# A change to a kernel

A Trainium2 kernel in raw Bass. Each change is traced through the code before it is run; then its result is given, and at the end why.

## The inputs

From the reference program:

~~~python
kernel_name = 'mk_recurrent_d4_jaxref_r8_ff26d2'
~~~

The reference program's inputs, by name, type and shape:

~~~text
L0_attn_x: float32 [2, 1024, 128]
L0_attn_Wq: float32 [128, 1024]
L0_attn_bq: float32 [1024]
L0_attn_Wk: float32 [128, 256]
L0_attn_bk: float32 [256]
L0_attn_Wv: float32 [128, 256]
L0_attn_bv: float32 [256]
L0_attn_Wo: float32 [1024, 128]
L0_attn_bo: float32 [128]
L0_ffn_Wr: float32 [128, 8]
L0_ffn_W1: float32 [8, 128, 512]
L0_ffn_b1: float32 [8, 512]
L0_ffn_W2: float32 [8, 512, 128]
L0_ffn_b2: float32 [8, 128]
L1_attn_W_K: float32 [16, 64, 128]
L1_attn_W_Q: float32 [16, 64, 128]
L1_attn_W_V: float32 [16, 64, 128]
L1_attn_W_O: float32 [128, 1024]
L1_ffn_Wr: float32 [128, 8]
L1_ffn_Wg: float32 [8, 128, 64]
L1_ffn_Wu: float32 [8, 128, 64]
L1_ffn_Wd: float32 [8, 64, 128]
L1_ffn_Sg: float32 [128, 128]
L1_ffn_Su: float32 [128, 128]
L1_ffn_Sd: float32 [128, 128]
L1_ffn_expert_bias: float32 [8]
L2_attn_w_qkv: float32 [128, 1536]
L2_attn_b_qkv: float32 [1536]
L2_attn_w_fc: float32 [512, 128]
L2_attn_b_fc: float32 [128]
L2_attn_gamma: float32 [128]
L2_attn_beta: float32 [128]
L2_ffn_w1_w: float32 [512, 128]
L2_ffn_w1_s: float32 [512]
L2_ffn_w2_w: float32 [512, 128]
L2_ffn_w2_s: float32 [512]
L2_ffn_h1_w: float32 [512, 512]
L2_ffn_h1_s: float32 [512]
L2_ffn_h2_w: float32 [512, 512]
L2_ffn_h2_s: float32 [512]
L2_ffn_w3_w: float32 [128, 512]
L2_ffn_w3_s: float32 [128]
L3_attn_Wq: float32 [128, 1024]
L3_attn_Wkv: float32 [128, 64]
L3_attn_null_kv: float32 [64]
L3_attn_Wout: float32 [1024, 128]
L3_ffn_Wr: float32 [128, 8]
L3_ffn_br: float32 [8]
L3_ffn_W1: float32 [8, 128, 512]
L3_ffn_b1: float32 [8, 512]
L3_ffn_W2: float32 [8, 512, 128]
L3_ffn_b2: float32 [8, 128]
~~~

## The kernel

This version passes the check below. Parts that the changes do not touch are left out, as marked.

~~~python
import numpy as np
import concourse.bass as bass
from concourse import mybir
from contextlib import ExitStack
F = mybir.dt.float32
FR = mybir.dt.float32r
BF = mybir.dt.bfloat16
U32 = mybir.dt.uint32
I32 = mybir.dt.int32
ALU = mybir.AluOpType
AF = mybir.ActivationFunctionType
X = mybir.AxisListType.X
# ... lines 13 to 21 left out
PIECES = {0: (("Wq", 0, 512, "wq"), ("Wq", 512, 512, "wq"), ("Wq_rot", 0, 512, "rq"), ("Wq_rot", 512, 512, "rq"),
# ... lines 23 to 31 left out
    def wait_ge(self, sem, count):
        if count > self.passed.get(sem.name, 0):
            self.eng.wait_ge(sem, count)
            self.passed[sem.name] = count
# ... lines 36 to 38 left out
    def mark(self, ins):
        ins.then_inc(self.sem, 1)
        self.n += 1
    def settle(self):
        self.stream.wait_ge(self.sem, self.n)
BANKS = {"xT": ("misc", 1), "rt_p": ("aux", 1), "rt_t": ("aux", 1), "rt_off": ("aux", 1), "rt_t2": ("aux", 1),
         "rt_rows": ("aux", 1), "bis": ("aux", 1), "bis_room": ("aux", 1), "bis_off": ("aux", 1),
         "q": ("aux", 1), "k": ("aux", 1), "max": ("aux", 1), "rows": ("aux", 1), "sn": ("aux", 1), "v": ("aux", 1),
         "score": ("score", 2), "pv0": ("pv", 1), "close": ("aux", 1), "out": ("aux", 1),
         "cols": ("tr", 1), "up": ("up", 1), "down": ("dn", 1),
# ... lines 49 to 55 stand in the diff
FAMILY = {k: "rt_v" for k in ("rt_w", "rt_sm", "rt_sm2", "rt_top", "rt_pn", "rt_scan", "rt_slot", "slots", "rt1_a", "rt1_b",
                              "rt3_a", "bis0", "bis_n", "bis_d", "bis_end", "bis_in", "bis_slot")}
FAMILY.update({"f2g": "f2t", "f2h": "f2t", "ln1": "ln", "aln1": "ln"})
class Order:
    def __init__(self):
        self.items, self.place, self.kinds, self.step = [], {}, {}, {}
        self.bank, self.turn, self.taken, self.fills, self.held = {}, {}, [0] * 8, [0] * 8, {}
    def add(self, *item):
        kind = item[0]
        self.kinds[kind] = self.kinds.get(kind, 0) + 1
        assert item not in self.place, item
        self.place[item] = self.kinds[kind]
        self.items.append(item)
        self.held = {b: until for b, until in self.held.items() if until != item}
        fam = FAMILY.get(kind)
        if kind == "f2h" and item[1]:
            fam = None
        if fam:
            self.kinds[fam] = self.step[item] = self.kinds.get(fam, 0) + 1
        name = kind if kind not in FIRST else kind + "0" if item[FIRST[kind]] == 0 else None
        if name in BANKS:
            pool, n = BANKS[name]
            if kind in ("q", "k") and item[1] == 0:
                n = 2
            got = []
            for _ in range(n):
                turn = self.turn.setdefault(pool, list(POOLS[pool]))
                b = next(x for x in turn if x not in self.held)
# ... lines 84 to 90 stand in the diff
            self.bank[item] = got
    def extend(self, items):
        for it in items:
            self.add(*it)
    def nth(self, *item):
        return self.place[item]
# ... lines 97 to 100 left out
def kv_of(L, h):
    return {0: h // 4, 1: h, 3: 0}[L]
# ... lines 103 to 137 stand in the diff
    od.add("kqz", L)
    if L == 3:
# ... lines 140 to 189 stand in the diff
    out = [[("rt_w", L)]] + [[("rt_p", L, g)] for g in range(4)]
# ... lines 191 to 199 left out
        return out
# ... lines 201 to 211 stand in the diff
    od.extend([("ew", L, 0), ("eld", L), ("xrows", L, 1), ("ew", L, 1), ("esplit", L, 0), ("xrows", L, 2), ("cols", L, 0), ("ew", L, 2)])
# ... lines 213 to 282 left out
        for it in att[:2]:
            od.extend(it)
        att = att[2:]
        for it in ffn[:1]:
# ... lines 287 to 300 left out
    od = Order()
# ... lines 302 to 326 left out
    od = whole_order()
# ... lines 328 to 330 left out
def memory(nc, ctx):
    uid = [0]
    def sb(stack, name, shape, dt=F):
        uid[0] += 1
        return stack.enter_context(nc.sbuf_tensor(f"{name}_{uid[0]}", shape, dt))
# ... lines 336 to 339 left out
    m.xh, m.xl = sb(ctx, "xh", [128, T]), sb(ctx, "xl", [128, T])
    m.ident = sb(ctx, "ident", [128, 128])
    m.maskQ = sb(ctx, "maskQ", [128, 512])
    m.ones = sb(ctx, "ones", [128, 64])
# ... lines 344 to 350 left out
    m.R, m.A, m.E = {}, {}, {}
# ... lines 352 to 365 left out
        r.S, r.kept, r.fidx, r.trash = (sb(stack, n, [128, NT, 2]) for n in ("S", "kept", "fidx", "trash"))
# ... lines 367 to 372 left out
        return r
# ... lines 374 to 380 stand in the diff
        if L == 0:
            a.rq = sb(stack, "rqh", [128, 1024]), sb(stack, "rql", [128, 1024])
            a.rk = sb(stack, "rkh", [128, 256]), sb(stack, "rkl", [128, 256])
# ... lines 384 to 390 stand in the diff
        a.wo = sb(stack, "wo", [128, 8, 128])
        a.qA, a.qB = ([sb(stack, f"q{n}{i}", [128, 512]) for i in range(6)] for n in "AB")
        a.kA, a.kB = ([sb(stack, f"k{n}{i}", [128, 1024]) for i in range(KV[L])] for n in "AB")
        a.vt = sb(stack, "vt", [128, 8, nv])
# ... lines 395 to 406 stand in the diff
    def experts(stack, L):
# ... lines 408 to 425 left out
        f.sel, f.selr = sb(stack, "sel", [8, 4, 128]), sb(stack, "selr", [8, 4, 128])
# ... lines 427 to 450 left out
    for L in (0, 1, 3):
# ... lines 452 to 465 left out
    m.bank = [ctx.enter_context(nc.psum_tensor(f"P{i}", [128, 512], F)) for i in range(8)]
    return m
def signals(nc, ctx):
    s = Box()
    def one(name):
        return ctx.enter_context(nc.semaphore(name))
    def some(name, n):
        return [one(f"{name}{i}") for i in range(n)]
    s.phase = one("phase")
    s.full, s.free = some("full", 8), some("free", 8)
# ... lines 476 to 495 stand in the diff
    s.f_in, s.u_in, s.t_in, s.a2_in, s.a2w_in, s.h_in = one("f_in"), some("u_in", 2), some("t_in", 2), one("a2_in"), some("a2w_in", 3), one("h_in")
    return s
class Plan:
    def __init__(self, od, s):
        self.od, self.s = od, s
        self.chunks = [(L, b, p, c) for L in ATT for b in range(2) for p in range(8) for c in range(2)]
        self.first = {L: min(i for i, ch in enumerate(self.chunks) if ch[0] == L) for L in ATT}
        self.rt = [it for it in od.items if it[0] in ("q", "k") and it[1] == 0]
        self.tiles = {L: [it for it in od.items if it[0] == "score" and it[1] == L] for L in ATT}
        self.parts = {it: i for L in ATT for i, it in enumerate(self.tiles[L])}
        self.heads, used = {}, [0] * 4
        self.k_act, self.k_vec, n, v = {}, {}, 0, 0
        for it in od.items:
            if it[0] == "k" and it[4] == 0:
                L, b, kp = it[1:4]
                for h in [2 * kp, 2 * kp + 1] if L != 3 else [0]:
                    slot = b if L == 3 else h % 4
                    self.heads[L, b, h] = slot, used[slot]
# ... lines 514 to 533 stand in the diff
    def filled(self, *item):
        b, _, f = self.od.bank[item][-1]
        return self.s.full[b], f
# ... lines 537 to 545 stand in the diff
    def q_slot(self, L, b, p, c):
# ... lines 547 to 553 stand in the diff
        return [2 * kp, 2 * kp + 1] if L != 3 else [0]
    def k_before(self, L, b, h):
        slot, use = self.heads[L, b, h]
        for (l, bb, hh), (sl, u) in self.heads.items():
# ... lines 558 to 560 left out
def tensor_program(nc, m, s, pl):
    od, P = pl.od, nc.tensor
    w = Stream(P)
    def mm(out, lhs, rhs, start, stop):
        return P.matmul(out, lhs, rhs, start=start, stop=stop)
    def mm3(out, lh, ll, rh, rl, start, stop):
        mm(out, lh.bitcast(FR), rh.bitcast(FR), start, False)
        mm(out, ll.bitcast(FR), rh.bitcast(FR), False, False)
        return mm(out, lh.bitcast(FR), rl.bitcast(FR), False, stop)
    def run(eng):
        phase = 0
        for item in od.items:
# ... lines 573 to 606 left out
            elif kind == "v":
# ... lines 608 to 614 left out
                mm3(ps[:, 0:wv], m.xh[:, rows], m.xl[:, rows], a.wv[0][:, o:o + wv], a.wv[1][:, o:o + wv], True, True).then_inc(s.full[b], 1)
            elif kind == "sn":
                a = m.A[3]
                w.wait_ge(s.null_v, 1)
# ... lines 619 to 640 stand in the diff
            elif kind == "rows":
# ... lines 642 to 649 stand in the diff
                wide = width(c, kt)
                ww = max(wide, 256)
                w.wait_ge(s.kqz, od.nth("kqz", L))
                if L == 0:
                    w.wait_ge(s.q_lo, od.nth("qlo", L, bb, p, c))
                else:
                    w.wait_ge(*pl.emptied("q", L, bb, p, c))
                for r in range(2):
# ... lines 658 to 672 stand in the diff
                    w.wait_ge(s.free[b], uses)
                    mm(st[:, 512 - ww:512], l1.bitcast(FR), a.qA[2 * slot + r][:, 512 - ww:512].bitcast(FR), True, False)
                    mm(st[:, 512 - ww:512], l2.bitcast(FR), a.qB[2 * slot + r][:, 512 - ww:512].bitcast(FR), False, True).then_inc(s.full[b], 1)
            elif kind == "pv":
# ... lines 677 to 682 left out
                for r in range(2):
                    hv = kv_of(L, 2 * p + r) * 64
                    if ("sel",) + k in od.place:
                        w.wait_ge(s.sel, od.nth("sel", *k))
# ... lines 687 to 713 stand in the diff
                t.then_inc(s.full[b], 1)
# ... lines 715 to 915 left out
def scalar_program(nc, m, s, pl):
    od, S = pl.od, nc.scalar
    w = Stream(S)
    own = Own(w, s.act)
    def run(eng):
        phase = 0
        for item in od.items:
# ... lines 923 to 946 left out
            elif kind == "xT":
# ... lines 948 to 950 left out
                if L == 2:
                    w.wait_ge(*pl.filled("f1u", g, 4))
                if L == 3:
                    w.wait_ge(*pl.filled("f2g", g, 3))
                    w.wait_ge(*pl.filled("a2v", g // 2, 3, 1))
# ... lines 956 to 967 stand in the diff
            elif kind == "qhi":
# ... lines 969 to 980 left out
            elif kind == "khi":
# ... lines 982 to 989 left out
                for r, h in enumerate(pl.key_heads(L, kp)):
                    old = pl.k_before(L, bb, h)
                    if old:
# ... lines 993 to 1001 stand in the diff
                w.wait_ge(s.full[b], f)
                if bb:
                    w.wait_ge(s.pv, od.nth("pv", L, 0, 7, 1, kts(L, 1)[-1]))
                S.copy(m.A[L].vt[:, n, o:o + wide], ps[:, 0:wide]).then_inc(s.free[b], 1)
            elif kind == "rows":
# ... lines 1007 to 1009 left out
                if i >= 2:
# ... lines 1011 to 1017 stand in the diff
                wide = width(c, kt)
                w.wait_ge(s.w_lo, od.nth("wsp", L, len(PIECES[L]) - 1))
                for r in range(2):
                    b, _, f = od.bank[item][r]
# ... lines 1022 to 1041 stand in the diff
                S.copy(m.wrh[:].bitcast(FR), m.R[L].wr[:]).then_inc(s.rt_wh, 1)
# ... lines 1043 to 1209 left out
def gpsimd_program(nc, m, s, pl, d, xgd, yd):
    od, G = pl.od, nc.gpsimd
    w = Stream(G)
    own = Own(w, s.pool)
    def run(eng):
        phase = 0
        for item in od.items:
# ... lines 1217 to 1230 left out
            elif kind == "sel":
# ... lines 1232 to 1234 left out
                eb, ek, _ = od.bank["score", L, bb, p, c, kt][1]
# ... lines 1236 to 1242 stand in the diff
                wide = width(c, kt)
                sl, old = slice(512 - wide, 512), pl.earlier(L, bb, p, c, 2)
                for r in range(2):
# ... lines 1246 to 1251 left out
                    if kt == 1:
# ... lines 1253 to 1256 left out
                        if wide < 512:
# ... lines 1258 to 1264 stand in the diff
                r = m.R[L]
# ... lines 1266 to 1289 left out
                                ALU.add).then_inc(s.resid, 1)
# ... lines 1291 to 1297 stand in the diff
    ov = out.rearrange("b (n p) d -> p (b n) d", p=128)
# ... lines 1299 to 1302 left out
    def run(eng):
        phase = 0
        for item in od.items:
# ... lines 1306 to 1354 left out
            elif kind == "qhi":
# ... lines 1356 to 1358 left out
                w.wait_ge(s.q_hi, 2 * n)
                Y.dma_start(a.qA[2 * slot + 1][0:64, :], a.qA[2 * slot + 1][64:128, :]).then_inc(s.q_dma[2 * slot + 1], 16)
            elif kind == "khi":
# ... lines 1362 to 1370 stand in the diff
                a, (slot, _) = m.A[L], pl.q_slot(*k)
                row = a.mrow[pl.chunk(*k) % 2]
                w.wait_ge(s.kqz, od.nth("kqz", L))
                w.wait_ge(*pl.emptied("rows", *k))
# ... lines 1375 to 1380 stand in the diff
                Y.dma_start(m.stage[i][:, 0:src.shape[1]], src).then_inc(s.early[i], 16)
# ... lines 1382 to 1453 left out
def vector_program(nc, m, s, pl):
    od, V = pl.od, nc.vector
    w = Stream(V)
    own = Own(w, s.vec)
    def chain(ins):
        own.mark(ins)
        own.settle()
# ... lines 1461 to 1467 left out
    def run(eng):
        phase = 0
        for item in od.items:
# ... lines 1471 to 1571 left out
            elif kind == "klo":
# ... lines 1573 to 1580 left out
                for r, h in enumerate(hs):
# ... lines 1582 to 1592 stand in the diff
                L, bb, n, o = k
# ... lines 1594 to 1599 left out
            elif kind == "max":
                L, bb, p, c, r, i, part = k
                n = pl.chunk(L, bb, p, c)
                wide = 128 * (i + 1) if part == c else 512
# ... lines 1604 to 1644 stand in the diff
                ld, y = a.rd
                b, _, _ = od.bank[("close",) + k][0]
                w.wait_ge(s.inv, od.nth("close", *k))
# ... lines 1648 to 1692 left out
            elif kind == "rt_top":
# ... lines 1694 to 1708 left out
                else:
                    w.wait_ge(s.rt_v, od.step["rt_top", L, 2])
                    chain(V.tensor_copy(r.ixf[:], r.ix8[:, :, 0:2]))
                    for kk in range(2):
                        ins = V.tensor_tensor(r.oh[:, :, kk, :], m.iota[:].unsqueeze(1).broadcast_to([128, NT, 8]),
# ... lines 1714 to 1873 left out
            elif kind == "comb":
# ... lines 1875 to 1877 left out
                for t in range(4):
                    n = 4 * g + t
                    w.wait_ge(s.c_act, 4 * od.nth(*item) - 3 + t)
                    ins = V.scalar_tensor_tensor(out=m.xf[:, n, :], in0=buf[:, t, :], scalar=m.wk[:, n, 1:2], in1=m.xf[:, n, :],
# ... lines 1882 to 1994 left out
def build_in(nc, d, out, od, ctx):
    m, s = memory(nc, ctx), signals(nc, ctx)
# ... lines 1997 to 2008 stand in the diff
    col = lambda v: c(v.reshape(-1, 128).T)
    rows = lambda v: c(np.broadcast_to(v.reshape(1, -1), (128, v.size)))
# ... lines 2011 to 2016 left out
    for L in (0, 3):
# ... lines 2018 to 2057 left out
    sel = np.zeros((8, 4, 128), np.float32)
# ... lines 2059 to 2061 left out
    inv = (np.float32(1.0) / np.float32(10000.0) ** (np.arange(0, 64, 2, dtype=np.float32) / np.float32(64))).astype(np.float32)
# ... lines 2063 to 2081 left out
~~~

## The check

Each version is built for the chip and then run in the instruction-level simulator with its race detector on. The run must end, and the outputs must be finite and agree with the reference within bounds. A version can fail by a data race, a semaphore race, a deadlock, NaN or inf, wrong values, a read of memory that it has not written, or a refusal by the build. The simulator fills memory that was never written with NaN and refuses most reads of bytes that still belong to an earlier tile.

## Change 1, to the kernel above

~~~diff
--- before.py
+++ after.py
@@ -49,7 +49,7 @@
          "f1g": ("f1", 1), "f1u": ("f1", 1), "f1w": ("f1", 1), "f1d": ("f1d", 1),
          "a2qk": ("big", 1), "a2v": ("big", 1), "a2s0": ("a2s", 1), "a2o": ("big", 1), "a2f0": ("a2f", 1),
          "f2g": ("f2", 2), "f2h": ("f2", 1), "f2d0": ("f2d", 1)}
-HELD = {"close": "div", "q": "qlo", "k": "klo"}
+HELD = {"close": "div",  "q": "qlo", "k": "klo"}
 FIRST = {"pv": 5, "a2s": 2, "a2f": 3, "f2d": 2}
 POOLS = {"aux": (4, 5, 6, 2), "score": (0, 1), "pv": (3, 7), "misc": (3, 7), "up": (0, 1, 2, 3), "dn": (4, 5), "tr": (6, 7),
          "f1": (0, 1, 2, 4, 5), "f1d": (6,), "big": (0, 1, 2), "a2s": (3,), "a2f": (7,), "f2": (4, 5), "f2d": (6,)}
@@ -84,7 +84,7 @@
                 turn.remove(b)
                 turn.append(b)
                 if kind in HELD and (kind == "close" or item[1] != 0):
-                    self.held[b] = (HELD[kind],) + item[1:]
+                    self.held[b] = ("dsum" if kind == "close" and item[1] == 3 else HELD[kind],) + item[1:]
                 self.fills[b] += kind != "pv"
                 got.append((b, self.taken[b], self.fills[b]))
                 self.taken[b] += 1
@@ -103,35 +103,21 @@
 def k_groups(L):
     return {0: ((0, 0), (1, 4)), 1: tuple((p, p) for p in range(8)), 3: ((0, 0),)}[L]
 def width(c, kt):
-    return 512 if kt == 8 else min(512, 512 * (c + 1) - 128 * kt)
+    return min(512, 512 * (c + 1) - 128 * kt)
 def kts(L, c):
-    return list(range(4 * c + 4)) + ([8] if L == 3 else [])
-def prepare(L, b, p):
-    lag = 0.025 if L == 0 else 0.0
-    kp = [g for g, at in k_groups(L) if at == p]
-    out = []
-    for c, at in enumerate((0.0, 0.32)):
-        out += [(at, ("q", L, b, p, c)), (at + 0.03 + lag, ("qhi", L, b, p, c)), (at + 0.045 + lag, ("qlo", L, b, p, c))]
-        if L == 0:
-            out.append((at + 0.02, ("radd", L, "q", b, p, c)))
-        if kp:
-            at += 0.03 if L != 0 else 0.08
-            out += [(at, ("k", L, b, kp[0], c)), (at + 0.03 + lag, ("khi", L, b, kp[0], c)), (at + 0.045 + lag, ("klo", L, b, kp[0], c))]
-            if L == 0:
-                out.append((at + 0.02, ("radd", L, "k", b, kp[0], c)))
-        at += 0.14 + lag
-        if c == 0:
-            units = [("max", L, b, p, 0, r, i, 0) for i in range(4) for r in range(2)]
-            end = at + 0.25
-            out.append((end + 0.06, ("rows", L, b, p, 0)))
-        else:
-            units = [("max", L, b, p, 1, r, i, part) for part in range(2) for i in range(4) for r in range(2)]
-            end = 1.0
-        out += [(at + (end - at) * (n // 2 * 2) / len(units), it) for n, it in enumerate(units)]
-    if L == 3:
-        out.append((1.02, ("mxc", L, b, p, 1)))
-    out.append((1.08, ("rows", L, b, p, 1)))
-    return sorted(out, key=lambda e: e[0])
+    return list(range(4 * c + 4))
+ROUNDS = ((0, 0), (0, 2), (1, 0), (1, 2), (1, 4), (1, 6))
+def project(L, kind, b, p, c):
+    out = [(kind, L, b, p, c)]
+    if L == 0:
+        out.append(("radd", L, kind, b, p, c))
+    return out + [(kind + "hi", L, b, p, c), (kind + "lo", L, b, p, c)]
+def row_items(L, b, p, c):
+    return ([("mxc", L, b, p, c), ("mxe", L, b, p, c)] if L == 3 else []) + [("rows", L, b, p, c)]
+def maxima(L, b, p):
+    first = [[("max", L, b, p, 0, r, i, 0) for i in h for r in range(2)] for h in ((0, 1), (2, 3))]
+    second = [[("max", L, b, p, 1, r, i, part) for i in h for r in range(2)] for part in range(2) for h in ((0, 1), (2, 3))]
+    return first + second
 def value_items(L, b):
     return [("v", L, b, n, o) for o in range(0, NV[L], 512) for n in range(8)]
 def attention_order(od, L, behind):
@@ -140,50 +126,90 @@
         od.add("null", L)
         od.add("sn", L)
     jobs = [(b, p) for b in range(2) for p in range(8)]
-    for _, it in prepare(L, 0, 0):
-        od.add(*it)
-    od.extend(value_items(L, 0))
     behind = list(behind)
-    pending, todo, waiting, slot = [], [], [], 0
-    def weigh(it):
-        od.add("pv", *it)
-        if it[4] == kts(L, it[3])[-1]:
-            pending.extend([(slot + 1, ("close",) + it[:4]), (slot + 2, ("div",) + it[:4]), (slot + 4, ("out",) + it[:4])])
+    def keys(j):
+        return [g for g, at in k_groups(L) if at == jobs[j][1]] if j < 16 else []
+    def side():
+        if behind:
+            od.extend(behind.pop(0))
+    b, p = jobs[0]
+    vals = value_items(L, b)
+    quarter = len(vals) // 4
+    for c in range(2):
+        od.extend(project(L, "q", b, p, c) + project(L, "k", b, keys(0)[0], c) + vals[:quarter])
+        del vals[:quarter]
+    groups = maxima(L, b, p)
+    od.extend(groups[0] + vals[:quarter] + groups[1] + vals[quarter:] + groups[2] + row_items(L, b, p, 0) + groups[3] + groups[4])
+    if L == 3:
+        od.add("nrd", L, b, p, 0)
+    od.extend(groups[5])
+    late = []
     for j, (b, p) in enumerate(jobs):
-        if j < 15:
-            todo = sorted(todo + [(j + at, it) for at, it in prepare(L, *jobs[j + 1])], key=lambda e: e[0])
-        steps = [(c, kt) for c in range(2) for kt in kts(L, c)]
-        cost = [0.8 + 2.0 * width(c, kt) / 512 for c, kt in steps]
-        if j and p == 0:
-            while waiting:
-                weigh(waiting.pop(0)[1])
-            od.extend(value_items(L, b))
-        for s, (c, kt) in enumerate(steps):
-            while c == 1 and kt == 0 and any(it[0] == "rows" and it[1:] == (L, b, p, 1) for _, it in todo):
-                od.add(*todo.pop(0)[1])
-            od.add("score", L, b, p, c, kt)
-            waiting.append((slot, (L, b, p, c, kt)))
-            for part in range(2):
-                now = j + (sum(cost[:s]) + cost[s] * (part + 1) / 2) / sum(cost)
-                while todo and todo[0][0] < now:
-                    od.add(*todo.pop(0)[1])
-                if j and behind:
-                    od.extend(behind.pop(0))
-                if not part:
-                    while waiting and slot - waiting[0][0] >= 2:
-                        weigh(waiting.pop(0)[1])
-                    if 4 * c <= kt < 8:
-                        od.add("sel", L, b, p, c, kt)
-                    for due in [x for x in pending if x[0] <= slot]:
-                        pending.remove(due)
-                        od.add(*due[1])
-            slot += 1
-        while todo and j < 15 and any(it[1] == L and it[0] in ("q", "max") or it[0] == "rows" and it[4] == 0 for _, it in todo):
-            od.add(*todo.pop(0)[1])
-    while waiting:
-        weigh(waiting.pop(0)[1])
-    for _, it in sorted(pending, key=lambda e: e[0]):
-        od.add(*it)
+        for r, (c, kt) in enumerate(ROUNDS):
+            nxt = jobs[j + 1] if j < 15 else None
+            after = []
+            def score(kt):
+                od.add("score", L, b, p, c, kt)
+                if kt >= 4 * c:
+                    od.add("sel", L, b, p, c, kt)
+                if kt:
+                    od.add("add", L, b, p, c, kt)
+            score(kt)
+            if j:
+                side()
+            if r == 0 and nxt:
+                od.extend(project(L, "q", *nxt, 0))
+                if keys(j + 1):
+                    pr = project(L, "k", nxt[0], keys(j + 1)[0], 0)
+                    od.extend(pr[:-2])
+                    after = pr[-2:]
+            if r == 1:
+                rows = row_items(L, b, p, 1)
+                od.extend(rows[:-1])
+                after = rows[-1:]
+                if j == 8:
+                    od.extend(value_items(L, 1))
+            if r == 2 and L == 3:
+                od.add("nrd", L, b, p, 1)
+            if r == 2 and nxt:
+                od.extend(project(L, "q", *nxt, 1))
+            if r == 3 and j:
+                od.add("out", L, *jobs[j - 1], 1)
+            if r == 4 and nxt:
+                if keys(j + 1):
+                    pr = project(L, "k", nxt[0], keys(j + 1)[0], 1)
+                    od.extend(pr[:-2])
+                    after = pr[-2:]
+                rows = row_items(L, *nxt, 0)
+                od.extend(rows[:-1])
+                after = after + rows[-1:]
+            if r == 5 and L == 3 and nxt:
+                od.add("nrd", L, *nxt, 0)
+            if r == 5:
+                od.add("out", L, b, p, 0)
+            if j:
+                side()
+            score(kt + 1)
+            od.extend(after)
+            if j:
+                side()
+            closed = (jobs[j - 1] + (1,)) if r == 1 and j else (b, p, 0) if r == 3 else None
+            if closed:
+                od.add("close", L, *closed)
+                if L == 3:
+                    od.add("dsum", L, *closed)
+            od.extend(late)
+            late = [("pv", L, b, p, c, kt), ("pv", L, b, p, c, kt + 1)]
+            if r == 0 and j:
+                od.extend(maxima(L, b, p)[5])
+            elif r and nxt:
+                od.extend(maxima(L, *nxt)[r - 1])
+            if closed:
+                od.add("div", L, *closed)
+            if j:
+                side()
+    od.extend(late)
+    od.extend([(k, L, 1, 7, 1) for k in ("close", "dsum", "div", "out") if L == 3 or k != "dsum"])
     for items in behind:
         od.extend(items)
 def router_order(L):
@@ -201,11 +227,11 @@
     if L == 3:
         out += [[("rt3_a", L)], [], [("rt_t", L, 0)], [], [("bis0", L)]]
         for bit in range(29, -1, -1):
-            out += [[("bis_n", L, bit)], [], [("bis", L, bit)], [], [("bis_d", L, bit)]]
+            out += [[("bis_n", L, bit)], [], [], [("bis", L, bit)], [], [("bis_d", L, bit)]]
         out += [[("bis_end", L)], [], [("bis_room", L)], [], [("bis_in", L)], [], [("bis_off", L)], [], [("bis_slot", L)], [],
                 [("rt_t2", L, 0)], [], [("slots", L)], []]
     for i in range(32):
-        out += [[("disp", L, i)], [], [], []]
+        out += [[("disp", L, i)], [], []]
     return out
 def expert_order(od, L):
     n, per = UNITS[L], UNITS[L] // 8
@@ -374,7 +400,7 @@
     def attention(stack, L):
         a = Box()
         nk, nv = NK[L], NV[L]
-        a.pr = [sb(stack, f"pr{i}", [128, 2, 512]) for i in range(5 if L == 3 else 4)]
+        a.pr = [sb(stack, f"pr{i}", [128, 2, 512]) for i in range(4)]
         a.wq = sb(stack, "wqh", [128, 1024]), sb(stack, "wql", [128, 1024])
         a.wk = sb(stack, "wkh", [128, nk]), sb(stack, "wkl", [128, nk])
         a.wv = a.wk if L == 3 else (sb(stack, "wvh", [128, nv]), sb(stack, "wvl", [128, nv]))
@@ -384,7 +410,6 @@
             a.cosT, a.sinT = sb(stack, "cosT", [128, 1024]), sb(stack, "sinT", [128, 1024])
             a.bcol, a.bv, a.bo = sb(stack, "bcol", [128, 20]), sb(stack, "bv", [128, 256]), sb(stack, "bo", [128, 128])
             a.rt = [[sb(stack, f"rt{i}{j}", [128, 512]) for j in range(2)] for i in range(3)]
-            a.khb = sb(stack, "khb", [128, 512])
         a.split = {"wq": a.wq, "wk": a.wk, "wv": a.wv}
         if L == 0:
             a.split.update(rq=a.rq, rk=a.rk)
@@ -395,12 +420,12 @@
         a.acc = [sb(stack, f"acc{i}", [128, 512]) for i in range(4)]
         a.z = [sb(stack, f"z{i}", [128, 512]) for i in range(2)]
         a.rd = [sb(stack, f"rd{i}", [128, 512]) for i in range(2)]
-        a.mx = [sb(stack, f"mx{i}", [128, 2, 2, 4]) for i in range(2)]
-        a.mrow = [sb(stack, f"mr{i}", [8, 128]) for i in range(2)]
+        a.mx = [sb(stack, f"mx{i}", [128, 40 if L == 3 else 16]) for i in range(2)]
+        a.mrow = [sb(stack, f"mr{i}", [40 if L == 3 else 8, 128]) for i in range(2)]
         if L == 3:
             a.nulr, a.ncol = sb(stack, "nulr", [128, 64]), sb(stack, "ncol", [128, 128])
-            a.nA, a.nB = sb(stack, "nA", [128, 128]), sb(stack, "nB", [128, 128])
-            a.vnul, a.one0 = sb(stack, "vnul", [128, 64]), sb(stack, "one0", [128, 64])
+            a.nr = [sb(stack, f"nr{i}", [128, 512]) for i in range(2)]
+            a.Ul, a.Ut = sb(stack, "Ul", [128, 16]), sb(stack, "Ut", [128, 16])
             a.U, a.Us, a.sn = sb(stack, "U", [128, 16]), sb(stack, "Us", [128, 16]), sb(stack, "sn", [128, NT, 16])
             a.tmpu = sb(stack, "tmpu", [128, 16, 64])
         return a
@@ -476,20 +501,21 @@
     s.pv = one("pv")
     s.vec = one("vec_step")
     s.const, s.w_lo, s.eps, s.shift, s.xn_v = one("const"), one("w_lo"), one("eps"), one("shift"), one("xn_v")
-    s.k_lo, s.q_lo, s.mxc = one("k_lo"), one("q_lo"), one("mxc")
+    s.k_lo, s.q_lo, s.mxc, s.z3 = one("k_lo"), one("q_lo"), one("mxc"), one("z3")
+    s.mxe, s.n_out, s.n_in = one("mxe"), one("n_out"), some("n_in", 2)
     s.null_v, s.rt_v, s.rt_id, s.xup, s.comb = one("null_v"), one("rt_v"), one("rt_id"), one("xup"), one("comb")
     s.e_lo, s.e_to, s.f1_lo, s.f2_hs, s.f2_lo = one("e_lo"), one("e_to"), one("f1_lo"), one("f2_hs"), one("f2_lo")
     s.a2_lo, s.a2_sub, s.a2_att = one("a2_lo"), one("a2_sub"), one("a2_att")
     s.act = one("act_step")
     s.w_hi, s.root, s.xn_a, s.x_hi = one("w_hi"), one("root"), one("xn_a"), one("x_hi")
-    s.q_hi, s.k_hi, s.inv, s.null_a = one("q_hi"), one("k_hi"), one("inv"), one("null_a")
+    s.q_hi, s.k_hi, s.inv = one("q_hi"), one("k_hi"), one("inv")
     s.rt_wh, s.rt_exp, s.xs, s.c_act, s.silu = one("rt_wh"), one("rt_exp"), one("xs"), one("c_act"), one("silu")
     s.e_hi, s.e_x, s.f1_hi, s.f2_hi, s.f2_act, s.a2_hi, s.a2_exp = (
         one("e_hi"), one("e_x"), one("f1_hi"), one("f2_hi"), one("f2_act"), one("a2_hi"), one("a2_exp"))
     s.pool, s.kqz, s.radd, s.sel, s.acc, s.ab0, s.resid = one("pool_step"), one("kqz"), one("radd"), one("sel"), one("acc"), one("ab0"), one("resid")
     s.x_in, s.const_in, s.rt_in, s.a_in, s.w_raw = some("x_in", 4), one("const_in"), one("rt_in"), one("a_in"), some("w_raw", 7)
     s.zx, s.zy = {0: one("zx0"), 3: one("zx3")}, {0: one("zy0"), 3: one("zy3")}
-    s.q_dma, s.k_dma = some("q_dma", 6), [some(f"k_dma{i}_", 2) for i in range(4)]
+    s.q_dma, s.k_dma = some("q_dma", 6), {i: some(f"k_dma{i}_", 2) for i in (0, 2)}
     s.disp, s.x_rows0, s.x_rows = some("disp", 2), one("x_rows0"), some("x_rows_", 4)
     s.early, s.e_in, s.w1_in, s.w2_in, s.y_out = some("early", 2), one("e_in"), some("w1_in", 3), some("w2_in", 5), some("y_out", 4)
     s.rows_in, s.out = some("rows_in", 4), some("out", 4)
@@ -514,20 +540,15 @@
                     used[slot] += 1
             if it[0] == "khi":
                 self.k_act[it[1:]] = n
-                n += {0: 3, 1: 2, 3: 1}[it[1]]
+                n += {0: 4, 1: 3, 3: 2}[it[1]]
             if it[0] == "klo":
                 self.k_vec[it[1:]] = v
                 v += {0: 2, 1: 1, 3: 0}[it[1]]
-        self.merged, n = {}, 0
-        for it in od.items:
-            if it[0] == "mxc":
-                n += 1
-                self.merged[it[1:]] = n
         self.adds, n = {}, 0
         for it in od.items:
-            if it[0] == "pv" and 0 < it[5] < 8:
+            if it[0] == "add":
                 n += 2
-                self.adds[it] = n
+                self.adds[it[1:]] = n
     def emptied(self, *item):
         b, k, _ = self.od.bank[item][-1]
         return self.s.free[b], k + 1
@@ -537,9 +558,18 @@
     def chunk(self, L, b, p, c):
         return chunk_no(L, b, p, c)
     def largest(self, L, b, p, c):
-        if (L, b, p, c) in self.merged:
-            return self.s.mxc, self.merged[L, b, p, c]
+        if L == 3:
+            return self.s.mxe, self.od.nth("mxe", L, b, p, c)
         return self.emptied("max", L, b, p, c, 1, 3, c)
+    def weighed(self, L, b, p, c):
+        if L == 3:
+            return self.s.z3, self.od.nth("div", L, b, p, c) - self.od.nth("div", 3, 0, 0, 0) + 1
+        return self.emptied("pv", L, b, p, c, 0)
+    def key_copies(self, L, b, p, r, part):
+        h = kv_of(L, 2 * p + r)
+        kp = h // 2 if L != 3 else 0
+        at = h - self.key_heads(L, kp)[0]
+        return self.k_act[L, b, kp, part] + {0: 2 * at + 1 + r, 1: 1 + 2 * r, 3: 1 + r}[L]
     def earlier(self, L, b, p, c, n):
         i = chunk_no(L, b, p, c) - n
         return self.chunks[i] if i >= self.first[L] else None
@@ -547,7 +577,7 @@
         i = chunk_no(L, b, p, c)
         return i % 3, i // 3
     def tile_slot(self, L, b, p, c, kt):
-        n = 5 if L == 3 else 4
+        n = 4
         i = self.parts["score", L, b, p, c, kt]
         return i % n, self.tiles[L][i - n][1:] if i >= n else None
     def key_heads(self, L, kp):
@@ -619,22 +649,18 @@
                 w.wait_ge(*pl.emptied("xT", 3, 3))
                 w.wait_ge(s.free[b], uses)
                 for n in range(NT):
-                    t = mm(ps[:, n * 16:n * 16 + 16], m.xh[:, n * 128:n * 128 + 128].bitcast(FR), a.U[:].bitcast(FR), True, True)
+                    sl = slice(n * 128, n * 128 + 128)
+                    t = mm3(ps[:, n * 16:n * 16 + 16], m.xh[:, sl], m.xl[:, sl], a.U[:], a.Ul[:], True, True)
                 t.then_inc(s.full[b], 1)
             elif kind == "max":
                 L, bb, p, c, r, i, part = k
                 a, (slot, _) = m.A[L], pl.q_slot(L, bb, p, c)
                 h = kv_of(L, 2 * p + r)
-                ks, kuse = pl.heads[L, bb, h]
-                rows, keys = slice(64 * r, 64 * r + 64), (a.kA, a.kB)[r][ks]
+                rows, keys = slice(64 * r, 64 * r + 64), (a.kA, a.kB)[r][pl.heads[L, bb, h][0]]
                 wide = 128 * (i + 1) if part == c else 512
                 ww = max(wide, 256)
                 w.wait_ge(s.q_hi, 2 * od.nth("qhi", L, bb, p, c) - 1 + r)
-                if r == 0:
-                    kp = h // 2 if L != 3 else 0
-                    w.wait_ge(s.k_hi, pl.k_act[L, bb, kp, part] + 1 + (h - pl.key_heads(L, kp)[0]))
-                else:
-                    w.wait_ge(s.k_dma[ks][part], 16 * kuse + 16)
+                w.wait_ge(s.k_hi, pl.key_copies(L, bb, p, r, part))
                 w.wait_ge(s.free[b], uses)
                 mm(ps[:, 0:ww], a.qA[2 * slot + r][rows, i * 128:i * 128 + 128].bitcast(FR),
                    keys[rows, part * 512:part * 512 + ww].bitcast(FR), True, True).then_inc(s.full[b], 1)
@@ -642,8 +668,8 @@
                 L, bb, p, c = k
                 w.wait_ge(*pl.largest(*k))
                 w.wait_ge(s.free[b], uses)
-                mx = m.A[L].mx[pl.chunk(*k) % 2]
-                P.transpose(ps[0:8, 0:128], mx[:, 0].rearrange("p r i -> p (r i)"), m.ident[:]).then_inc(s.full[b], 1)
+                cols = 40 if L == 3 else 8
+                P.transpose(ps[0:cols, 0:128], m.A[L].mx[pl.chunk(*k) % 2][:, 0:cols], m.ident[:]).then_inc(s.full[b], 1)
             elif kind == "score":
                 L, bb, p, c, kt = k
                 a, (slot, use) = m.A[L], pl.q_slot(L, bb, p, c)
@@ -658,15 +684,14 @@
                     h = kv_of(L, 2 * p + r)
                     ks, kuse = pl.heads[L, bb, h]
                     kp = h // 2 if L != 3 else 0
-                    if kt < 8:
-                        l1, l2 = a.kA[ks][:, kt * 128:kt * 128 + 128], a.kB[ks][:, kt * 128:kt * 128 + 128]
-                        if L == 0:
-                            w.wait_ge(s.k_lo, pl.k_vec[L, bb, kp, kt // 4] + 2)
-                        else:
-                            w.wait_ge(*pl.emptied("k", L, bb, kp, kt // 4))
-                        w.wait_ge(s.k_dma[ks][kt // 4], 16 * kuse + 16)
+                    l1, l2 = a.kA[ks][:, kt * 128:kt * 128 + 128], a.kB[ks][:, kt * 128:kt * 128 + 128]
+                    if L == 0:
+                        w.wait_ge(s.k_lo, pl.k_vec[L, bb, kp, kt // 4] + 2)
                     else:
-                        l1, l2 = a.nA[:], a.nB[:]
+                        w.wait_ge(*pl.emptied("k", L, bb, kp, kt // 4))
+                    w.wait_ge(s.k_hi, pl.k_act[L, bb, kp, kt // 4] + {0: 4, 1: 3, 3: 2}[L])
+                    if L == 1 and r == 0:
+                        w.wait_ge(s.k_dma[ks][kt // 4], 16 * (kuse - pl.heads[1, 0, ks][1]) + 16)
                     b, uses, _ = od.bank[item][r]
                     st = m.bank[b]
                     w.wait_ge(s.q_dma[2 * slot + r], 32 * use + 32)
@@ -687,27 +712,23 @@
                     else:
                         eb, ek, _ = od.bank["score", L, bb, p, c, kt][r]
                         w.wait_ge(s.free[eb], ek + 1)
-                    t = mm(m.bank[b][64 * r:64 * r + 64, 512 - wide:512], a.vt[:, kt, hv:hv + 64] if kt < 8 else a.vnul[:],
+                    t = mm(m.bank[b][64 * r:64 * r + 64, 512 - wide:512], a.vt[:, kt, hv:hv + 64],
                            a.pr[slot][:, r, 512 - wide:512], kt == 0, kt == kts(L, c)[-1])
                 t.then_inc(s.pv, 1)
             elif kind == "close":
                 L, bb, p, c = k
                 a = m.A[L]
-                w.wait_ge(s.acc, pl.adds[("pv",) + k + (4 * c + 3,)])
+                w.wait_ge(s.acc, pl.adds[k + (4 * c + 3,)])
                 w.wait_ge(s.free[b], uses)
                 for r in range(2):
-                    t = mm(ps[64 * r:64 * r + 64, :], m.ones[:], a.acc[2 * (pl.chunk(*k) % 2) + r][:], True, L != 3)
-                if L == 3:
-                    slot, _ = pl.tile_slot(L, bb, p, c, 8)
-                    for r in range(2):
-                        t = mm(ps[64 * r:64 * r + 64, :], a.one0[:], a.pr[slot][:, r, :], False, True)
+                    t = mm(ps[64 * r:64 * r + 64, :], m.ones[:], a.acc[2 * (pl.chunk(*k) % 2) + r][:], True, True)
                 t.then_inc(s.full[b], 1)
             elif kind == "out":
                 L, bb, p, c = k
                 a = m.A[L]
                 z = a.z[pl.chunk(*k) % 2]
                 w.wait_ge(s.a_in, {0: 16 * 6, 1: 16 * 7, 3: 16 * 10}[L])
-                w.wait_ge(*pl.emptied("pv", L, bb, p, c, 0))
+                w.wait_ge(*pl.weighed(*k))
                 w.wait_ge(s.free[b], uses)
                 for n in range(4):
                     t = mm(ps[:, n * 128:n * 128 + 128], z[:, n * 128:n * 128 + 128], a.wo[:, p, :], True, True)
@@ -956,12 +977,6 @@
                 S.copy(m.xh[:, sl].bitcast(FR), ps[:]).then_inc(s.x_hi, 1)
             elif kind == "kqz":
                 S.preload_act_table_set("natural_log_exp_and_others")
-            elif kind == "null":
-                a = m.A[3]
-                w.wait_ge(s.a_in, 16 * 10)
-                own.mark(S.copy(a.nA[:].bitcast(FR), a.ncol[:]))
-                own.settle()
-                S.copy(a.nB[:].bitcast(FR), a.nA[:]).then_inc(s.null_a, 1)
             elif kind == "sn":
                 w.wait_ge(s.full[b], f)
                 S.copy(m.A[3].sn[:].rearrange("p n h -> p (n h)"), ps[:, 0:256]).then_inc(s.free[b], 1)
@@ -993,9 +1008,8 @@
                         w.wait_ge(*pl.filled(*old))
                     slot = pl.heads[L, bb, h][0]
                     S.copy(a.kA[slot][0:64, cs].bitcast(FR), src[64 * r:64 * r + 64, :]).then_inc(s.k_hi, 1)
-                    if L == 0 and r == 1:
-                        w.wait_ge(s.k_lo, pl.k_vec[k])
-                        S.copy(a.khb[64:128, :].bitcast(FR), src[64:128, :]).then_inc(s.k_hi, 1)
+                    if L != 1 or r == 1:
+                        S.copy(a.kB[slot][64:128, cs].bitcast(FR), src[64 * r:64 * r + 64, :]).then_inc(s.k_hi, 1)
             elif kind == "v" and k[0] != 0:
                 L, bb, n, o = k
                 wide = min(512, NV[L] - o)
@@ -1011,7 +1025,16 @@
                     slot, use = (i - 2) % 3, (i - 2) // 3
                     for r in range(2):
                         w.wait_ge(s.q_dma[2 * slot + r], 32 * use + 32)
-                S.mul(m.A[L].mrow[i % 2][:], ps[0:8, 0:128], -1.0).then_inc(s.free[b], 1)
+                row = m.A[L].mrow[i % 2]
+                if L == 3:
+                    if i - 2 >= pl.first[3]:
+                        w.wait_ge(s.n_out, 16 * od.nth("rows", *pl.chunks[i - 2]) - 16 * (od.nth("rows", 3, 0, 0, 0) - 1))
+                    S.copy(row[32:40, :], ps[32:40, 0:128])
+                S.mul(row[0:8, :], ps[0:8, 0:128], -1.0).then_inc(s.free[b], 1)
+            elif kind == "mxe":
+                mx = m.A[3].mx[pl.chunk(*k) % 2]
+                w.wait_ge(s.mxc, od.nth("mxc", *k))
+                S.activation(mx[:, 32:40], mx[:, 16:24], AF.Exp, scale=0.125).then_inc(s.mxe, 1)
             elif kind == "score":
                 L, bb, p, c, kt = k
                 a, (slot, old) = m.A[L], pl.tile_slot(*k)
@@ -1022,20 +1045,22 @@
                     w.wait_ge(s.full[b], f)
                     if old:
                         w.wait_ge(s.pv, od.nth("pv", *old))
-                        if old[4] == 8:
-                            w.wait_ge(*pl.filled("close", *old[:4]))
-                        else:
-                            w.wait_ge(s.acc, pl.adds[("pv",) + old[:4] + (max(old[4], 1),)])
+                        w.wait_ge(s.acc, pl.adds[old[:4] + (max(old[4], 1),)])
                     S.activation(a.pr[slot][:, r, 512 - wide:512], m.bank[b][:, 512 - wide:512], AF.Exp, scale=0.125).then_inc(s.free[b], 1)
-            elif kind == "close":
+            elif kind == "close" and k[0] != 3 or kind == "div" and k[0] == 3:
                 L, bb, p, c = k
                 a, old = m.A[L], pl.earlier(*k, 1)
-                w.wait_ge(s.full[b], f)
+                if L == 3:
+                    w.wait_ge(*pl.emptied("close", *k))
+                    src = a.rd[0]
+                else:
+                    w.wait_ge(s.full[b], f)
+                    src = ps
                 if old:
-                    w.wait_ge(*pl.emptied("pv", *old, 0))
-                own.mark(S.activation(a.rd[0][:], ps[:], AF.Ln))
+                    w.wait_ge(*pl.weighed(*old))
+                own.mark(S.activation(a.rd[1][:], src[:], AF.Ln))
                 own.settle()
-                S.activation(a.rd[1][:], a.rd[0][:], AF.Exp, scale=-1.0).then_inc(s.inv, 1)
+                S.activation(a.rd[1][:], a.rd[1][:], AF.Exp, scale=-1.0).then_inc(s.inv, 1)
             elif kind == "rt_w":
                 L, = k
                 w.wait_ge(s.rt_in, {0: 16 * 5, 1: 16 * 7, 3: 16 * 13}[L])
@@ -1236,7 +1261,7 @@
                 w.wait_ge(s.free[eb], ek + 1)
                 tile = m.A[L].pr[slot][:, :, o:o + 128]
                 G.affine_select(tile, tile, [[0, 2], [1, 128]], ALU.is_ge, 0.0, 0, -1).then_inc(s.sel, 1)
-            elif kind == "pv" and 0 < k[4] < 8:
+            elif kind == "add":
                 L, bb, p, c, kt = k
                 a, (slot, _) = m.A[L], pl.tile_slot(*k)
                 first, _ = pl.tile_slot(L, bb, p, c, 0)
@@ -1258,7 +1283,7 @@
                             G.tensor_copy(acc[:, 0:512 - wide], p0[:, 0:512 - wide])
                         G.tensor_tensor(acc[:, sl], p0[:, sl], pt[:, sl], ALU.add).then_inc(s.acc, 1)
                     else:
-                        w.wait_ge(s.acc, pl.adds[item] - 3 + r)
+                        w.wait_ge(s.acc, pl.adds[k] - 3 + r)
                         G.tensor_tensor(acc[:, sl], acc[:, sl], pt[:, sl], ALU.add).then_inc(s.acc, 1)
             elif kind == "disp":
                 L, i = k
@@ -1291,7 +1316,7 @@
     return run
 def y_count(L, u):
     return 48 * (u // 4 + 1 + (0 if L == 0 else 4))
-def sync_program(nc, m, s, pl, d, out, xgd, yd):
+def sync_program(nc, m, s, pl, d, out, xgd, yd, nd):
     od, Y = pl.od, nc.sync
     w = Stream(Y)
     xv = d["x"].rearrange("b (n p) d -> p (b n) d", p=128)
@@ -1362,9 +1387,9 @@
                 L, bb, kp, c = k
                 a, cs = m.A[L], slice(c * 512, c * 512 + 512)
                 w.wait_ge(s.kqz, od.nth("kqz", L))
-                for r, h in enumerate(pl.key_heads(L, kp)):
-                    slot = pl.heads[L, bb, h][0]
-                    w.wait_ge(s.k_hi, pl.k_act[k] + r + 1)
+                if L == 1:
+                    slot = pl.heads[L, bb, 2 * kp][0]
+                    w.wait_ge(s.k_hi, pl.k_act[k] + 1)
                     Y.dma_start(a.kB[slot][64:128, cs], a.kA[slot][0:64, cs]).then_inc(s.k_dma[slot][c], 16)
             elif kind == "rows":
                 L, bb, p, c = k
@@ -1375,6 +1400,17 @@
                 for r in range(2):
                     Y.dma_start(a.qB[2 * slot + r][0:1, :].rearrange("o (i n) -> o i n", n=128),
                                 row[4 * r:4 * r + 4, :]).then_inc(s.q_dma[2 * slot + r], 16)
+                if L == 3:
+                    Y.dma_start(nd[pl.chunk(*k) - pl.first[3]], row[32:40, :]).then_inc(s.n_out, 16)
+            elif kind == "nrd":
+                L, bb, p, c = k
+                i, old = pl.chunk(*k) - pl.first[3], pl.earlier(*k, 2)
+                w.wait_ge(s.n_out, 16 * od.nth("rows", *k) - 16 * (od.nth("rows", 3, 0, 0, 0) - 1))
+                if old:
+                    w.wait_ge(*pl.emptied("pv", *old, 0))
+                for r in range(2):
+                    src = nd[i, 4 * r:4 * r + 4, :].rearrange("i n -> (i n)").unsqueeze(0).broadcast_to([64, 512])
+                    Y.dma_start(m.A[3].nr[i % 2][64 * r:64 * r + 64, :], src).then_inc(s.n_in[i % 2], 16)
             elif kind == "early":
                 L, i = k
                 src = (d["L1_G"][:, 0:512], d["L1_G"][:, 512:640])[i] if L == 1 else d[f"L{L}_W1"][i]
@@ -1582,11 +1618,11 @@
                     slot = pl.heads[L, bb, h][0]
                     done = s.k_lo if L == 0 or r < len(hs) - 1 else s.free[b]
                     if L == 0 and r == 1:
-                        w.wait_ge(s.k_hi, n + 3)
-                        V.tensor_tensor(a.kA[slot][64:128, cs].bitcast(FR), src[64:128, :], a.khb[64:128, :],
+                        w.wait_ge(s.k_hi, n + 4)
+                        V.tensor_tensor(a.kA[slot][64:128, cs].bitcast(FR), src[64:128, :], a.kB[slot][64:128, cs],
                                         ALU.subtract).then_inc(done, 1)
                     else:
-                        w.wait_ge(s.k_hi, n + 1 + r)
+                        w.wait_ge(s.k_hi, n + {0: 1, 1: 3, 3: 2}[L])
                         V.tensor_tensor(a.kA[slot][64:128, cs].bitcast(FR), src[64 * r:64 * r + 64, :], a.kA[slot][0:64, cs],
                                         ALU.subtract).then_inc(done, 1)
             elif kind == "v" and k[0] == 0:
@@ -1604,41 +1640,61 @@
                 w.wait_ge(s.full[b], f)
                 if n >= 2:
                     w.wait_ge(*pl.filled("rows", *pl.chunks[n - 2]))
-                mx = m.A[L].mx[n % 2]
+                mx, j = m.A[L].mx[n % 2], 4 * r + i
                 if part < c:
-                    V.reduce_max(mx[:, 1, r, i:i + 1], ps[:, 0:wide], X).then_inc(s.free[b], 1)
+                    V.reduce_max(mx[:, 8 + j:9 + j], ps[:, 0:wide], X).then_inc(s.free[b], 1)
                     continue
-                if L == 3:
-                    w.wait_ge(*pl.emptied("sn", 3))
-                    least = m.A[3].sn[:, bb * 8 + 4 * c + i, 2 * p + r:2 * p + r + 1]
-                elif c:
+                if c:
                     w.wait_ge(*pl.emptied("max", L, bb, p, c, r, i, 0))
-                    least = mx[:, 1, r, i:i + 1]
+                    least = mx[:, 8 + j:9 + j]
                 else:
                     least = -3e38
                 V.tensor_tensor_reduce(ps[:, 0:wide], ps[:, 0:wide], m.maskQ[:, 512 - wide:512], 1.0, least, ALU.add, ALU.max,
-                                       mx[:, 0, r, i:i + 1]).then_inc(s.free[b], 1)
+                                       mx[:, j:j + 1]).then_inc(s.free[b], 1)
             elif kind == "mxc":
                 L, bb, p, c = k
-                mx = m.A[L].mx[pl.chunk(*k) % 2]
+                mx = m.A[3].mx[pl.chunk(*k) % 2]
+                big, dif = (mx[:, o:o + 8].rearrange("p (h n) -> p h n", h=2) for o in (0, 16))
+                null = m.A[3].sn[:, bb * 8 + 4 * c:bb * 8 + 4 * c + 4, 2 * p:2 * p + 2].rearrange("p n h -> p h n")
                 w.wait_ge(*pl.emptied("max", L, bb, p, c, 1, 3, c))
-                V.tensor_tensor(mx[:, 0], mx[:, 0], mx[:, 1], ALU.max).then_inc(s.mxc, 1)
+                w.wait_ge(*pl.emptied("sn", 3))
+                chain(V.tensor_tensor(big, big, null, ALU.max))
+                V.tensor_tensor(dif, null, big, ALU.subtract).then_inc(s.mxc, 1)
             elif kind == "null":
                 a = m.A[3]
+                for t in a.mx:
+                    own.mark(V.memset(t[:], 0.0))
                 w.wait_ge(s.a_in, 16 * 10)
-                w.wait_ge(s.null_a, 1)
-                V.tensor_tensor(a.nA[64:128, :].bitcast(FR), a.ncol[64:128, :], a.nA[64:128, :], ALU.subtract)
-                chain(V.memset(a.nB[0:64, :], 0.0))
-                V.memset(a.nB[0:1, :], 1.0)
-                V.memset(a.vnul[:], 0.0)
-                chain(V.memset(a.one0[:], 0.0))
-                V.memset(a.one0[0:1, :], 1.0)
-                V.tensor_copy(a.vnul[0:1, :], a.nulr[0:1, :])
                 w.wait_ge(s.w_hi, od.nth("wsp", 3, 1))
-                chain(V.tensor_tensor(a.tmpu[:], a.wq[0][:].rearrange("p (h j) -> p h j", j=64),
-                                      a.nulr[:].unsqueeze(1).broadcast_to([128, 16, 64]), ALU.mult))
-                chain(V.reduce_sum(a.Us[:], a.tmpu[:], X))
-                V.tensor_copy(a.U[:].bitcast(FR), a.Us[:]).then_inc(s.null_v, 1)
+                w.wait_ge(s.w_lo, od.nth("wsp", 3, 1))
+                for half, to in zip(a.wq, (a.Us, a.Ut)):
+                    chain(V.tensor_tensor(a.tmpu[:], half[:].rearrange("p (h j) -> p h j", j=64),
+                                          a.nulr[:].unsqueeze(1).broadcast_to([128, 16, 64]), ALU.mult))
+                    chain(V.reduce_sum(to[:], a.tmpu[:], X))
+                chain(V.tensor_tensor(a.Us[:], a.Us[:], a.Ut[:], ALU.add))
+                chain(V.tensor_copy(a.U[:].bitcast(FR), a.Us[:]))
+                V.tensor_tensor(a.Ul[:].bitcast(FR), a.Us[:], a.U[:], ALU.subtract).then_inc(s.null_v, 1)
+            elif kind == "dsum":
+                L, bb, p, c = k
+                a, i, old = m.A[3], pl.chunk(*k) - pl.first[3], pl.earlier(*k, 2)
+                b, _, f = od.bank[("close",) + k][0]
+                w.wait_ge(s.full[b], f)
+                w.wait_ge(s.n_in[i % 2], 32 * (i // 2 + 1))
+                V.tensor_tensor(a.rd[0][:], m.bank[b][:], a.nr[i % 2][:], ALU.add).then_inc(s.free[b], 1)
+                b, _, _ = od.bank["pv", L, bb, p, c, 0][0]
+                w.wait_ge(s.pv, od.nth("pv", L, bb, p, c, kts(L, c)[-1]))
+                if old:
+                    w.wait_ge(*pl.filled("out", *old))
+                V.scalar_tensor_tensor(out=a.z[i % 2][:], in0=a.nr[i % 2][:], scalar=a.ncol[:, 0:1], in1=m.bank[b][:],
+                                       op0=ALU.mult, op1=ALU.add).then_inc(s.free[b], 1)
+            elif kind == "div" and k[0] == 3:
+                a = m.A[3]
+                z, (ld, y) = a.z[pl.chunk(*k) % 2], a.rd
+                w.wait_ge(s.inv, od.nth("close", *k))
+                w.wait_ge(*pl.emptied("pv", *k, 0))
+                chain(V.scalar_tensor_tensor(out=ld[:], in0=ld[:], scalar=-1.0, in1=y[:], op0=ALU.mult, op1=ALU.mult))
+                chain(V.scalar_tensor_tensor(out=y[:], in0=ld[:], scalar=2.0, in1=y[:], op0=ALU.add, op1=ALU.mult))
+                V.tensor_tensor(z[:], z[:], y[:], ALU.mult).then_inc(s.z3, 1)
             elif kind == "div":
                 L, bb, p, c = k
                 a, old = m.A[L], pl.earlier(*k, 2)
@@ -1997,12 +2053,13 @@
     pl = Plan(od, s)
     xgd = {L: nc.dram_tensor(f"xg{L}", (r + 2 * T, D + 1), F, kind="Internal").ap() for L, r in ROWS.items()}
     yd = {L: nc.dram_tensor(f"yd{L}", (2 * T + r, D), F, kind="Internal").ap() for L, r in ROWS.items()}
+    nd = nc.dram_tensor("null_share", (32, 8, 128), F, kind="Internal").ap()
     block = ctx.enter_context(nc.Block())
     block.tensor(tensor_program(nc, m, s, pl))
     block.scalar(scalar_program(nc, m, s, pl))
     block.vector(vector_program(nc, m, s, pl))
     block.gpsimd(gpsimd_program(nc, m, s, pl, d, xgd, yd))
-    block.sync(sync_program(nc, m, s, pl, d, out, xgd, yd))
+    block.sync(sync_program(nc, m, s, pl, d, out, xgd, yd, nd))
 def _layout(a):
     c = np.ascontiguousarray
     rot = lambda w: c(w.reshape(w.shape[:-1] + (-1, 2, 32))[..., ::-1, :].reshape(w.shape))
~~~

### Trace

**Step 1. The hunks, in order.**
- `HELD`: spacing only. In `add`, an L=3 close bank is held until `dsum`.
- `width`/`kts`: tile kt=8 goes. `prepare` gives way to `project`, `row_items`, `maxima` and `ROUNDS`; `attention_order` is rewritten with new kinds `add`, `mxe`, `nrd`, `dsum`.
- `router_order`: empty slots move.
- Memory: `pr` is 4 slots, `khb`, `nA`, `nB`, `vnul`, `one0` go; `nr`, `Ul`, `Ut` come; `mx` is 40 or 16 wide, `mrow` 40 or 8 rows.
- Signals: `z3`, `mxe`, `n_out`, `n_in` x2 come; `null_a` and four of eight `k_dma` go.
- Plan: `k_act` steps 4/3/2, `adds` keyed by `item[1:]`, new `weighed`, `key_copies`.
- Tensor: `sn` in three passes, max waits on `key_copies`, 40-column transpose, shorter close.
- Scalar: kB copies, row 32:40 copy, `mxe`, Ln/Exp into `rd[1]`.
- GpSimd: sums run under `add`. Sync: one kB DMA for L=1, `nd` write and broadcast read.
- Vector: klo counts, mx columns, `null`, `mxc`, `dsum`, L=3 `div`. Build: DRAM `nd` (32, 8, 128).

**Step 2. Bank holds.** Could a fill wait for a release that comes later in the order? For L=3 round 3: close, dsum, late pv, maxima, div. The bank is held to `dsum`, whose first instruction does `.then_inc(s.free[b], 1)`. For L=0/1 it stays held to `div`, and the maxima between take the other three aux banks. For L=1 round 4, k is held to `klo`, which stands in `after`. For L=0, k takes two unheld banks, but only a score (banks 0, 1) is printed between it and `klo`; `side()` could add something there, and L=0's `behind` is left out.

**Step 3. pv banks 3 and 7.** Chunk (j,0) starts pv in round 1; chunk (j-1,1), whose last pv came in round 0, is released by its round-1 dsum or div. Chunk (j,1) starts in round 3, after that. The two alternate, and each bank's previous owner is released earlier in the order. At the end, `od.extend(late)` precedes the last close, dsum, div, out. No cycle.

**Step 4. Four pr slots.** Round 0 fills slots 0,1; round 1 fills 2,3; round 2's first score needs slot 0 free. Its pv was appended at the end of round 1 and its add in round 0. `pl.adds[old[:4] + (max(old[4], 1),)]` makes a kt=0 tile wait for add kt=1, so the first operand is covered. Adds: each item counts 2; add m, r=0 waits `2m-3`, the previous r=0 add. Close waits `k + (4 * c + 3,)`: kt=3 or 7, the last add. Acc reuse: (j,1) first adds in round 2, and close (j-1,1) is in round 1.

**Step 5. q slots and maxima.** q(nxt,0) in round 0 reuses the slot of (j-1,1), last scored in the previous job. q(nxt,1) in round 2 reuses that of (j,0), last scored in round 1. Groups 0 and 1 are in rounds 1 and 2, rows(nxt,0) in round 4; groups 2,3,4 in rounds 3,4,5, with k(nxt,1) split in round 4 before group 4 needs part 1; group 5 in the next round 0, rows(·,1) in round 1, score c=1 in round 2. Each producer precedes its consumer.

**Step 6. Key counts.** L=0 does A,B,A,B (4); L=1 A,A,B (3); L=3 A,B (2). `key_copies`: L=0 gives 2*at+1 for A and +2 for B; L=1 gives 1 and 3; L=3 gives 1 and 2. All match. Vector klo for L=1 waits n+3 and L=3 n+2, so the two engines never read that PSUM bank together. L=0's r=0 waits only n+1 while Scalar goes on copying; is `src` PSUM there? Its assignment is left out, though the earlier form had the same n+1 wait beside a later Scalar copy of `src`. The final klo waits n+4, so all copies are finished before k_lo reaches its total.

**Step 7. k_dma.** Only L=1, head 2p: slots 0 and 2, the two keys kept. The wait `16 * (kuse - pl.heads[1, 0, ks][1]) + 16` starts at 16 for heads 0 and 2. Overwriting kB in slot 0 comes after Scalar's wait for the old score, and the DMA waits for Scalar's copy. Jobs j and j+1 use different slot pairs, so no wait is for a later score.

**Step 8. Null share through mx.** Columns: 0:8 big, 8:16 part 0, 16:24 dif, 32:40 exp. Are 24:32, and 8:16 of the even tile, written before the 40-column transpose? `V.memset(t[:], 0.0)` over both tiles is marked and settled by the next chain. `mxe` waits mxc; the transpose waits mxe. The next overwrite of mx waits for rows i-2 filled. PSUM rows 32:40 start at a quadrant, and `row[32:40]` is written before the `mul` whose increment Sync awaits; Scalar is a strict FIFO. Head/tile layout 4r+i agrees with the rearranged sn slice.

**Step 9. n_out and n_in.** The DMA page warns that two DMAs in flight on one semaphore can fill each other's count. Could rows i+1 be in flight while `n_out` waits for i? Sync order is rows i, nrd i, rows i+1; nrd i waits the full 16*(i+1) before Sync goes on. Middle case i=5: wait 96, DMA 6 not issued. Scalar's wait for chunk i-2 is therefore also met only by full completions. `n_in[i%2]`: i=0 wants 32, i=2 64, i=31 512; nrd i+2 waits for the pv bank emptied by dsum i, after dsum's own n_in wait. The last index 31 fits `nd`.

**Step 10. dsum and div.** dsum reads close and pv, one PSUM input per instruction. z is rewritten only after out of i-2 is filled. Scalar's Ln waits close emptied, writes rd[1], after `weighed(old)`: z3 counts 1 at chunk 1, 31 at the last. `inv` is incremented once per close in all layers, so `od.nth("close", *k)` holds. Vector div then forms (2 - d·y)·y; rd[0] is rewritten by div itself and then by the next dsum, both on Vector after inv was seen. L=0/1 fetches the close bank and no Ln operand is visible; its arithmetic is left out.

**Step 11. Arithmetic.** Removed kt=8 gave exp(null - max) to denominator and null·share to the sum. Both return through `nr` and `ncol[:, 0:1]`; ncol held the null vector in both halves, as the old nA subtraction used it. Is the same max subtracted? Scores take it through a FR product, the share takes fp32 `big`. A rounding there would shift the null weight slightly; its size is not given by the Trainium skill. `sn` now gains its low parts, with Ul written before null_v.

**Step 12. Space.** L=3: -4096 (pr) -1024 -512 +4096 (nr) +128 +192 = -1216 bytes per partition. Semaphores: +5, -5.

**Step 13. Weighing.** No printed line leads to a cycle, a race or an unwritten read. The riskiest new access is the DRAM round trip of the null share, closed by nrd's wait on `n_out` before its reads and dsum's wait on `n_in`. Left over are the rounding mismatch of step 11 and unseen lines around `behind` and the add waits. The forecast is a pass, with small wrong values as the next possibility.

Verdict before the run: it passes the check (chance of passing: 77 in 100).

### Result

The version passed the check.

## Why change 1 passed

A near version failed with a data race:

~~~text
PsumBankConflict: PSUM bank conflict (core 0): DVE READ(P6) and the earlier Activation READ(P6) both use PSUM bank 6, partitions 64-95, and nothing orders them: the earlier instruction is Activation instruction #768 and engine DVE is only synchronized with Activation instructions through #767.
Prior Instruction I-14595 : ACT TensorCopy out=[dt.float32r@kB1_183_set+65536:[[1024, 64], [1, 512]]] in=[dt.float32@P6_set+32768:[[512, 64], [1, 512]]]  update:S[k_hi]++1
[cut]
~~~

From that version to this one:

~~~diff
--- before.py
+++ after.py
@@ -692,5 +692,5 @@
                     w.wait_ge(s.k_hi, pl.k_act[L, bb, kp, kt // 4] + {0: 4, 1: 3, 3: 2}[L])
                     if L == 1 and r == 0:
-                        w.wait_ge(s.k_dma[ks][kt // 4], 16 * kuse + 16)
+                        w.wait_ge(s.k_dma[ks][kt // 4], 16 * (kuse - pl.heads[1, 0, ks][1]) + 16)
                     b, uses, _ = od.bank[item][r]
                     st = m.bank[b]
@@ -1623,5 +1623,5 @@
                                         ALU.subtract).then_inc(done, 1)
                     else:
-                        w.wait_ge(s.k_hi, n + 1 + r)
+                        w.wait_ge(s.k_hi, n + {0: 1, 1: 3, 3: 2}[L])
                         V.tensor_tensor(a.kA[slot][64:128, cs].bitcast(FR), src[64 * r:64 * r + 64, :], a.kA[slot][0:64, cs],
                                         ALU.subtract).then_inc(done, 1)
~~~

The easiest place to break is the L=1 key path. Scalar makes three copies out of one key bank: kA for r=0, kA for r=1, then the added `S.copy(a.kB[slot][64:128, cs].bitcast(FR), src[64 * r:64 * r + 64, :])` for r=1. Vector's `klo` subtracts from the same bank. The near version waited `n + 1 + r`, so for r=1 it waited n+2, the two kA copies, while the third copy could still be reading.

The message fits: the prior instruction is a Scalar copy into `kB1` from P6 with offset 32768, which is partition 64 at 512 elements a row. Vector is synchronized only through #767, not #768. Vector's own line is cut, so that it is the r=1 `klo` subtraction is likely, not printed.

`w.wait_ge(s.k_hi, n + {0: 1, 1: 3, 3: 2}[L])` waits for all three copies at L=1. At L=3 it waits for both, where the old n+1 left the kB copy of `src[0:64]` open; that case was not run.

The deciding rule is the Trainium skill's PSUM page: two engines may not access one bank and 32-partition quadrant at once, reads against reads included. The message enforces the same rule.

On a chip. No chip run of this version is shown, and a pass in the simulator leaves that open.

The trace in hindsight. The forecast was right. Step 6 decided the PSUM bank conflict that the near version met: it recounted the copies as 4, 3 and 2 and tied the L=1 wait n+3 and the L=3 wait n+2 to the two engines never reading "that PSUM bank together". The near run confirms that this was a live risk. The recounts agree: -1216 bytes, 96 at i=5, 512 at i=31, and five semaphores each way. Steps 2, 6, 10 and 11 leaned on left-out lines or an unstated size: `behind`, the L=0 `src`, the L=0/1 division, and the null-share rounding. The pass settles for the simulator that these doubts do not break the check.

To carry over. When a change adds another copy out of a PSUM bank that a second engine also reads, recount that engine's wait so that it covers the last copy from the shared quadrants, not just the copy that produces its operand.
